# A change to a kernel

A Trainium2 kernel in raw Bass. Each change is traced through the code before it is run; then its result is given, and at the end why.

## The inputs

From the reference program:

~~~python
kernel_name = 'mk_adaln_ffn_d1_seqx_r4_7f282e'
_drawn_inputs = setup_inputs
def setup_inputs(seed: int=0):
    np.random.seed(seed)
    _w = jnp.asarray
    def _rec_inputs():
        import jax
        import jax.numpy as jnp
        _rk = jax.random.key(seed)
        x = -7.109e-05 + 0.9999 * jax.random.normal(jax.random.fold_in(_rk, 1), (32, 64, 1024), jnp.float32)
        _lenS = 64 - jax.random.randint(jax.random.fold_in(_rk, 7), (32,), 0, max(1, 64 // 4) + 1, jnp.int32)
        _lenS2 = 64 - jax.random.randint(jax.random.fold_in(_rk, 8), (32,), 0, max(1, 64 // 4) + 1, jnp.int32)
        itok_B_0_15 = jax.random.randint(jax.random.fold_in(_rk, 11), (32,), 0, 16, jnp.int32)
        return (x, itok_B_0_15)
    x, itok_B_0_15 = _rec_inputs()
    def _L0_cond_setup():
        import jax, jax.numpy as jnp
        import numpy as np
        B, C, T = (64, 64, 1024)
        S, D = (16, 64)
        key = jax.random.key(seed)
        k1, k2, k3 = jax.random.split(key, 3)
        x = jax.random.normal(k1, (B, C, T), dtype=jnp.float32)
        condition = jax.random.randint(k2, (B,), 0, S, dtype=jnp.int64)
        bound = float(np.sqrt(6.0 / C))
        weights = jax.random.uniform(k3, (S, C, D), dtype=jnp.float32, minval=-bound, maxval=bound)
        return {'x': x, 'condition': condition, 'weights': weights}
    _L0_cond_all = _L0_cond_setup()
    _L0_cond_in = {k: v for k, v in _L0_cond_all.items() if k in ('weights',)}
    del _L0_cond_all
    def _L0_ffn_setup():
        import jax, jax.numpy as jnp
        import numpy as np
        B, S, D, F = (4, 512, 1024, 4096)
        key = jax.random.key(seed)
        k = jax.random.split(key, 5)
        scale_in = 1.0 / np.sqrt(D)
        scale_out = 1.0 / np.sqrt(F)
        return {'input': jax.random.normal(k[0], (B, S, D), dtype=jnp.float32), 'inter_w': jax.random.normal(k[1], (D, F), dtype=jnp.float32) * scale_in, 'inter_b': jax.random.normal(k[2], (F,), dtype=jnp.float32) * 0.02, 'output_w': jax.random.normal(k[3], (F, D), dtype=jnp.float32) * scale_out, 'output_b': jax.random.normal(k[4], (D,), dtype=jnp.float32) * 0.02}
    _L0_ffn_all = _L0_ffn_setup()
    _L0_ffn_in = {k: v for k, v in _L0_ffn_all.items() if k in ('inter_w', 'inter_b', 'output_w', 'output_b')}
    del _L0_ffn_all
    return {'x': x, 'itok_B_0_15': itok_B_0_15, 'L0_cond_weights': _L0_cond_in['weights'], 'L0_ffn_inter_w': _L0_ffn_in['inter_w'], 'L0_ffn_inter_b': _L0_ffn_in['inter_b'], 'L0_ffn_output_w': _L0_ffn_in['output_w'], 'L0_ffn_output_b': _L0_ffn_in['output_b']}
def setup_inputs(seed=0):
    import zlib
    import numpy as np
    out = dict(_drawn_inputs(seed))
    spreads = {}
    factors = {'L0_ffn_inter_b': 5.585, 'L0_ffn_output_b': 3.976}
    for name, (base, spread) in spreads.items():
        noise = np.random.default_rng([zlib.crc32(name.encode()), seed]).standard_normal(out[name].shape)
        drawn = base * np.exp(spread * noise) if base else spread * noise
        out[name] = jnp.asarray(drawn.astype(out[name].dtype))
    for name, factor in factors.items():
        out[name] = (out[name] * factor).astype(out[name].dtype)
    return out
~~~

## The kernel

This version passes the check below.

~~~python
from contextlib import ExitStack
import concourse.bass as bass
from concourse import mybir
F32 = mybir.dt.float32
F32R = mybir.dt.float32r
I32 = mybir.dt.int32
ALU = mybir.AluOpType
ACT = mybir.ActivationFunctionType
P = 128
BANK = 512
KIB = 1024
BASE = 1152
PRODUCTS = 7
FRESH = (0, 1, 5)
ROLE = (0, 1, 0, 1, 0, 1, 0)
def build(nc, x, itok, cond_w, w1, b1, w2, b2, out):
    B, C, D = x.shape
    SETS = cond_w.shape[0]
    F = w1.shape[1]
    PER = P // C
    PASSES = 2
    TILES = B // PER // PASSES
    KB = D // P
    KH = KB // 2
    GROUP = 512
    NG = F // GROUP
    PAIRS = 2 * NG
    CHUNKS = 2 * PRODUCTS
    S1STEPS = NG * CHUNKS
    S2STEPS = PAIRS * PRODUCTS
    STEPS = S1STEPS + S2STEPS
    RING = 3
    LAG = 5
    WARM = 15
    HRING = 4
    TB = 4
    assert (PER, TILES, KB, NG, PASSES) == (2, 8, 8, 8, 2)
    x_tok = x.rearrange("(h j s) c t -> h (s c) j t", h=PASSES, s=PER)
    out_tok = out.rearrange("(h j s) c t -> h (s c) j t", h=PASSES, s=PER)
    cond_sets = cond_w.rearrange("s c d -> c s d")
    w1_v = w1.rearrange("(k p) f -> p k f", p=P)
    w2_v = w2.rearrange("(g k b p) d -> k b p g d", k=2, b=2, p=P)
    h_mem = nc.dram_tensor("h_mem", [PASSES, PRODUCTS, NG, P, 2 * BANK], F32, kind="Internal").ap()
    y_raw_mem = nc.dram_tensor("y_raw_mem", [KH, P, 4, BANK], F32, kind="Internal").ap()
    y_mem = nc.dram_tensor("y_mem", [PRODUCTS, P, 2, KH, BANK], F32, kind="Internal").ap()
    with ExitStack() as ctx:
        def at(name, kib, shape, dt=F32):
            return nc.alloc_sbuf_tensor_at(name, [P, *shape], dt, offset=BASE + int(kib * KIB))
        def sem(name):
            return ctx.enter_context(nc.semaphore(name))
        W11 = at("W11", 0, [PAIRS, BANK])
        W12 = at("W12", 32, [PAIRS, BANK])
        W22 = at("W22", 64, [PAIRS, BANK])
        W21 = at("W21", 96, [PAIRS, BANK])
        y = [at(f"y{i}", 16 * i, [2, KH, BANK], F32R) for i in range(PRODUCTS)]
        y_whole = {i: at(f"y_whole{i}", 16 * i + 8, [KH, BANK]) for i in (2, 3, 4, 5, 6)}
        b11 = t1_y = y_whole[2]
        b22 = y_whole[3]
        b12 = t3_y = y_whole[4]
        b21 = y_whole[5]
        t2_y = t4_y = y_whole[6]
        w1_raw = [at("w1_raw0", 112, [KB, GROUP]), at("w1_raw1", 128, [KB, GROUP])]
        c11, c12, c22, c21 = (at(n, 144 + 4 * i, [2, BANK]) for i, n in enumerate(("c11", "c12", "c22", "c21")))
        acc = at("acc", 128, [TILES, D])
        x1 = [at(f"x1_{j}", k, [D]) for j, k in enumerate((128, 132, 136, 140, 156, 216, 200, 184))]
        lhs = [at(f"lhs{i}", 160 + 4 * i, [2, BANK], F32R) for i in range(RING)]
        rhs = [at(f"rhs{i}", 172 + 4 * i, [2, BANK], F32R) for i in range(RING)]
        s4_w, s1_w, s2_w = (at(n, 172 + 4 * i, [KH, 2 * P]) for i, n in enumerate(("s4_w", "s1_w", "s2_w")))
        x0 = at("x0", 172, [TILES, D])
        y1_stage = [at(f"y1_stage{i}", 188 + 4 * i, [KB, P]) for i in range(2)]
        h_raw = [at(f"h_raw{i}", 184 + 4 * i, [2, BANK]) for i in range(HRING)]
        hs1, hs2, hs3, hs4 = (at(f"hs{i + 1}", 200 + 4 * i, [2, BANK]) for i in range(4))
        y1_in = at("y1_in", 184, [4, BANK])
        y1_out = [at(f"y1_out{i}", 192 + 4 * i, [2, BANK], F32R) for i in range(2)]
        cond_all = at("cond_all", 204, [SETS, C])[0:C]
        wdiag = at("wdiag", 208, [PASSES * TILES, P])
        b2_all = at("b2_all", 216, [D])
        b1_rows = at("b1_rows", 220, [P])
        b1_col = at("b1_col", 220.5, [F // P])
        ident = at("ident", 220.75, [F // P])
        itok_sb = at("itok_sb", 221, [B], I32)
        ones = at("ones", 96, [2 * P])
        table_ahead = at("table_ahead", 221.25, [8])
        ps = ctx.enter_context(nc.psum_tensor("ps", [P, 8, BANK], F32))
        itok_in = sem("itok_in")
        cond_in = sem("cond_in")
        b1_in = sem("b1_in")
        b2_in = sem("b2_in")
        x0_in = [sem(f"x0_in{j}") for j in range(TILES)]
        x0_half = sem("x0_half")
        x1_in = [sem(f"x1_in{j}") for j in range(TILES)]
        x_in = [sem(f"x_in{j}") for j in range(TILES)]
        w1_in = [[sem(f"w1_in{i}{k}") for k in range(2)] for i in range(2)]
        w2_in = {q: [sem(f"w2_in{q}{i}") for i in range(2)] for q in ("11", "12", "22", "21")}
        h_in = [sem(f"h_in{i}") for i in range(HRING)]
        y1_staged = [sem(f"y1_staged{i}") for i in range(2)]
        y1_back = sem("y1_back")
        y1_kept = [sem(f"y1_kept{i}") for i in range(2)]
        y_in = [sem(f"y_in{i}") for i in range(PRODUCTS)]
        c11_kept, c21_kept, c22_kept = sem("c11_kept"), sem("c21_kept"), sem("c22_kept")
        hs_kept = [sem(f"hs_kept{i + 1}") for i in range(4)]
        out_kept = [sem(f"out_kept{i}") for i in range(5)]
        out_done = sem("out_done")
        ones_made = sem("ones_made")
        wdiag_zero = sem("wdiag_zero")
        picked = [sem(f"picked_{e}") for e in ("pool", "act", "dve")]
        picked1 = sem("picked1")
        ident_zero = sem("ident_zero")
        ident_made = sem("ident_made")
        s_made = [sem(f"s_made{i + 1}") for i in range(4)]
        t_made = [sem(f"t_made{i + 1}") for i in range(4)]
        b1_turned = sem("b1_turned")
        cond_done = sem("cond_done")
        cond1_done = sem("cond1_done")
        step_done = sem("step_done")
        tile_done = sem("tile_done")
        kept_act = sem("kept_act")
        y1_taken = sem("y1_taken")
        y_hi = sem("y_hi")
        lhs_hi = sem("lhs_hi")
        rhs_hi = sem("rhs_hi")
        s1_copied = sem("s1_copied")
        p5_copied = sem("p5_copied")
        s2_copied = sem("s2_copied")
        c11_gelu, c12_gelu, c21_gelu, c22_gelu = (sem(f"{n}_gelu") for n in ("c11", "c12", "c21", "c22"))
        y1_hi = sem("y1_hi")
        b1_ready = sem("b1_ready")
        kept_dve = sem("kept_dve")
        y_t = sem("y_t")
        y_split = sem("y_split")
        lhs_lo = sem("lhs_lo")
        rhs_lo = sem("rhs_lo")
        c11_added, c12_added, c22_added = (sem(f"{n}_added") for n in ("c11", "c12", "c22"))
        hs_made = [sem(f"hs_made{i + 1}") for i in range(4)]
        b2_added = sem("b2_added")
        acc_added = sem("acc_added")
        y1_t = sem("y1_t")
        y1_split = sem("y1_split")
        block = ctx.enter_context(nc.Block())
        def blk(b):
            return slice(b * P, (b + 1) * P)
        def step1(h, g, c):
            return h * STEPS + g * CHUNKS + c
        def step2(h, j, q=0):
            return h * STEPS + S1STEPS + j * PAIRS + q
        def rhs_n(h, j, q=0):
            return h * S2STEPS + j * PAIRS + q
        def pair_of(j, q):
            return (q + PAIRS // 2) % PAIRS if j == PRODUCTS - 1 else q
        def bank1(h, g, role, p):
            return 4 * ((g + h) % 2) + 2 * role + p
        def bank2(h, j, tb):
            return 4 * ((ROLE[j] + h) % 2) + tb
        def w1_part(h, g, c):
            i, p = divmod(c, 2)
            raw = w1_raw[g % 2]
            lo, hi = slice(p * P, (p + 1) * P), slice((2 + p) * P, (3 + p) * P)
            return (raw[:, 0:KH, lo], s1_w[:, :, lo], s2_w[:, :, lo], s4_w[:, :, lo],
                    raw[:, 0:KH, hi], raw[:, KH:KB, lo], raw[:, KH:KB, hi])[i]
        def split1(s, part):
            return lhs[s % RING][:, part, :].rearrange("p (k f) -> p k f", k=KH)
        def w2_part(j, q):
            return (W11, W11, W11, W22, W12, W21, W21)[j][:, pair_of(j, q), :]
        def h_part(j, q):
            n = j * NG + q // 2
            return n % HRING, h_raw[n % HRING][:, q % 2, :]
        def y1_item(g, c):
            slot = 6 * (g - 1) + c // 2 - 1
            kb, i = divmod(slot, PRODUCTS + 2)
            return kb * PRODUCTS + i - 2 if 0 < g < NG - 1 and c in range(2, CHUNKS, 2) and i >= 2 else None
        BEHIND = (1, 1, 3, 3, 5, 5, 7, 9)
        def pick(engine, i):
            j, s = divmod(i, PER)
            which = engine.value_load(itok_sb[0:1, i:i + 1], min_val=0, max_val=SETS - 1)
            rows = slice(s * C, (s + 1) * C)
            return wdiag[rows, j:j + 1, rows], cond_all[:, bass.ds(which, 1), :]
        QUARTER = ((0, 0), (1, 1), (0, 1), (0, 1), (1, 1), (0, 0), (1, 0))
        @block.sync
        def _(sp):
            def load_w1(h, g):
                i = g % 2
                n = h * NG + g
                if n >= 2 and g >= 2:
                    sp.wait_ge(lhs_lo, step1(h, g - 2, CHUNKS))
                for k in range(2):
                    sp.dma_start(w1_raw[i][:, k * KH:(k + 1) * KH, :],
                                 w1_v[:, k * KH:(k + 1) * KH, g * GROUP:(g + 1) * GROUP]).then_inc(w1_in[i][k], 16)
            def keep(h, product, g, tile, done):
                sp.dma_start(h_mem[h, product, g], tile[:].rearrange("p b t -> p (b t)")).then_inc(done, 16)
            def keep_rest(h, g):
                n = h * NG + g + 1
                sp.wait_ge(hs_made[0], n)
                keep(h, 1, g, hs1, hs_kept[0])
                sp.wait_ge(c11_gelu, 2 * n)
                keep(h, 0, g, c11, c11_kept)
                if g == NG - 1:
                    load_h(h, HRING)
                if (h, g) == (0, 0):
                    for i in range(2):
                        sp.wait_ge(y1_staged[i], 32 * TB)
                    sp.dma_start(y1_in[:], y_raw_mem[0]).then_inc(y1_back, 16)
                sp.wait_ge(hs_made[2], n)
                keep(h, 4, g, hs3, hs_kept[2])
                sp.wait_ge(c21_gelu, 2 * n)
                keep(h, 5, g, c21, c21_kept)
                if g == NG - 1:
                    load_h(h, HRING + 1)
                sp.wait_ge(hs_made[1], n)
                keep(h, 2, g, hs2, hs_kept[1])
                sp.wait_ge(hs_made[3], n)
                keep(h, 3, g, hs4, hs_kept[3])
            def load_h(h, n):
                j, i = divmod(n, NG)
                g = (i + NG // 2) % NG if j == PRODUCTS - 1 else i
                kept = (c11_kept, hs_kept[0], hs_kept[1], hs_kept[3], hs_kept[2], c21_kept, c22_kept)[j]
                sp.wait_ge(kept, 16 * (h * NG + g + 1))
                if n >= HRING:
                    sp.wait_ge(lhs_lo, step2(h, 0, 2 * (n - HRING) + 2))
                elif h > 0:
                    sp.wait_ge(lhs_lo, step2(h - 1, PRODUCTS))
                else:
                    sp.wait_ge(y1_kept[n % 2], 16 * KH * PRODUCTS // 2)
                sp.dma_start(h_raw[n % HRING][:].rearrange("p b t -> p (b t)"), h_mem[h, j, g]).then_inc(h_in[n % HRING], 16)
            def load_w2(q, half):
                k, n = int(q[0]) - 1, int(q[1]) - 1
                tile = {"11": W11, "12": W12, "22": W22, "21": W21}[q]
                for b in range(2):
                    gs = slice(half * NG // 2, (half + 1) * NG // 2)
                    pairs = slice(half * NG + b, (half + 1) * NG, 2)
                    sp.dma_start(tile[:, pairs, :], w2_v[k, b][:, gs, n * BANK:(n + 1) * BANK]).then_inc(w2_in[q][half], 16)
            def keep_y1(item):
                kb, i = divmod(item, PRODUCTS)
                sp.wait_ge(y1_split, item + 1)
                sp.dma_start(y_mem[i][:, :, kb, :], y1_out[item % 2][:].bitcast(F32)).then_inc(y1_kept[item % 2], 16)
                if i == PRODUCTS - 1 and kb + 1 < KH:
                    sp.dma_start(y1_in[:], y_raw_mem[kb + 1]).then_inc(y1_back, 16)
            def load_x(h, j):
                sp.dma_start(acc[:, j, :], x_tok[h, :, j, :]).then_inc(x_in[j], 16)
            def store(h, j, done):
                m, n = QUARTER[j]
                cols = slice(n * BANK, (n + 1) * BANK)
                sp.dma_start(out_tok[h, :, 4 * m:4 * m + 4, cols], acc[:, 4 * m:4 * m + 4, cols]).then_inc(done, 16)
            def load_y(i):
                sp.dma_start(y[i][:].bitcast(F32), y_mem[i]).then_inc(y_in[i], 16)
            sp.dma_start(cond_all[:, 0:SETS // 2], cond_sets[:, 0:SETS // 2]).then_inc(cond_in, 16)
            sp.dma_start(x0[:, 0, 0:BANK], x_tok[0, :, 0, 0:BANK]).then_inc(x0_half, 16)
            sp.dma_start(x0[:, 0, BANK:D], x_tok[0, :, 0, BANK:D]).then_inc(x0_in[0], 16)
            for j in range(1, TILES):
                sp.dma_start(x0[:, j, :], x_tok[0, :, j, :]).then_inc(x0_in[j], 16)
            load_w1(0, 0)
            for j in range(TILES):
                if j == TILES - 2:
                    sp.wait_ge(cond_done, 2 * KB)
                sp.dma_start(x1[j][:], x_tok[1, :, j, :]).then_inc(x1_in[j], 16)
            for j in range(TILES):
                sp.wait_ge(y1_taken, 2 * (j + 1))
                n, cols = j // TB, blk(j % TB)
                for k in range(2):
                    sp.dma_start(y_raw_mem[:, :, 2 * k + n, cols].rearrange("k p t -> p k t"),
                                 y1_stage[j % 2][:, k * KH:(k + 1) * KH, :]).then_inc(y1_staged[j % 2], 16)
                if j == TB:
                    load_w1(0, 1)
            for h in range(PASSES):
                for g in range(NG):
                    if g + 1 < NG and (h, g) != (0, 0):
                        if (h, g) == (1, 0):
                            sp.wait_ge(out_kept[0], 16)
                            sp.wait_ge(out_kept[1], 16)
                        load_w1(h, g + 1)
                    if g > 0:
                        keep_rest(h, g - 1)
                    if (h, g) == (0, 2):
                        sp.dma_start(b2_all[:], b2.partition_broadcast(P)).then_inc(b2_in, 16)
                    if h == 0:
                        for c in range(CHUNKS):
                            if y1_item(g, c) is not None:
                                keep_y1(y1_item(g, c))
                    if g == NG - 1:
                        for n in range(HRING):
                            load_h(h, n)
                        sp.wait_ge(step_done, step1(h, g, 4))
                        for half in range(2):
                            load_w2("11", half)
                        sp.wait_ge(step_done, step1(h, g, 8))
                        for half in range(2):
                            load_w2("12", half)
                    sp.wait_ge(c22_gelu, 2 * (h * NG + g + 1))
                    keep(h, 6, g, c22, c22_kept)
                keep_rest(h, NG - 1)
                for n in range(HRING + 2, PRODUCTS * NG):
                    load_h(h, n)
                    if n == 6:
                        sp.wait_ge(lhs_lo, step1(h, NG - 1, CHUNKS))
                        for j in range(TB):
                            load_x(h, j)
                    if n == 7:
                        sp.wait_ge(c11_kept, 16 * (h + 1) * NG)
                        sp.wait_ge(c21_kept, 16 * (h + 1) * NG)
                        sp.wait_ge(c22_kept, 16 * (h + 1) * NG)
                        sp.wait_ge(hs_made[3], (h + 1) * NG)
                        for j in range(TB, TILES):
                            load_x(h, j)
                    if n == 8:
                        sp.wait_ge(step_done, step1(h, NG - 1, 12))
                        for half in range(2):
                            load_w2("22", half)
                    if n == 12:
                        sp.wait_ge(step_done, step1(h, NG - 1, CHUNKS))
                        for half in range(2):
                            load_w2("21", half)
                    if h == 0:
                        if n == 44:
                            sp.wait_ge(t_made[2], PAIRS)
                            sp.wait_ge(rhs_lo, rhs_n(h, 4))
                            load_y(4)
                            load_y(5)
                        if n == 46:
                            sp.wait_ge(rhs_lo, rhs_n(h, 5))
                            load_y(2)
                            load_y(3)
                        if n == 52:
                            sp.wait_ge(t_made[3], PAIRS)
                            load_y(0)
                            load_y(1)
                    if n == 45:
                        sp.wait_ge(b2_added, (h + 1) * TILES)
                        sp.wait_ge(acc_added, (h * PRODUCTS + 4) * 2)
                        store(h, 3, out_kept[0] if h == 0 else out_done)
                    if n == 47:
                        sp.wait_ge(acc_added, (h * PRODUCTS + 5) * 2)
                        store(h, 4, out_kept[2] if h == 0 else out_done)
                    if n == 54:
                        sp.wait_ge(acc_added, (h * PRODUCTS + 6) * 2)
                        store(h, 5, out_kept[1] if h == 0 else out_done)
                if h == 0:
                    sp.wait_ge(rhs_lo, rhs_n(h, 6, PAIRS // 2))
                    load_w1(1, 0)
                    m, n = QUARTER[6]
                    cols = slice(n * BANK, (n + 1) * BANK)
                    for u in range(2):
                        sp.wait_ge(acc_added, PRODUCTS * 2 - 1 + u)
                        rows = slice(4 * m + 2 * u, 4 * m + 2 * u + 2)
                        sp.dma_start(out_tok[0, :, rows, cols], acc[:, rows, cols]).then_inc(out_kept[3 + u], 16)
                    load_y(6)
            m, n = QUARTER[6]
            for tb in range(TB):
                sp.wait_ge(acc_added, (2 * PRODUCTS - 1) * 2 + tb + 1)
                cols = slice(n * BANK, (n + 1) * BANK)
                sp.dma_start(out_tok[1, :, 4 * m + tb, cols], acc[:, 4 * m + tb, cols]).then_inc(out_done, 16)
            for i in range(5):
                sp.wait_ge(out_kept[i], 16)
            sp.wait_ge(out_done, 16 * (3 + TB))
        @block.gpsimd
        def _(pool):
            pool.dma_start(itok_sb[0:1], itok.rearrange("(o b) -> o b", o=1)).then_inc(itok_in, 16)
            nc.gpsimd.memset(wdiag[0:C, :, C:P], 0.0).then_inc(wdiag_zero, 1)
            nc.gpsimd.memset(wdiag[C:P, :, 0:C], 0.0).then_inc(wdiag_zero, 1)
            nc.gpsimd.memset(ident[0:F // P], 0.0).then_inc(ident_zero, 1)
            pool.wait_ge(ident_zero, 1)
            nc.gpsimd.affine_select(out=ident[0:F // P], in_=ident[0:F // P], compare_op=ALU.not_equal, fill=1.0, base=0,
                                    pattern=[[-1, F // P]], channel_multiplier=1).then_inc(ident_made, 1)
            pool.wait_ge(itok_in, 16)
            pool.wait_ge(cond_in, 32)
            for i in range(0, TILES * PER, 3):
                to, of = pick(pool, i)
                nc.gpsimd.tensor_copy(to, of).then_inc(picked[0], 1)
            pool.wait_ge(picked[0], 6)
            def picks1(first_j, end_j):
                for i in range((TILES + first_j) * PER, (TILES + end_j) * PER):
                    to, of = pick(pool, i)
                    nc.gpsimd.tensor_copy(to, of).then_inc(picked1, 1)
                pool.wait_ge(picked1, end_j * PER)
            picks1(0, TILES)
            for h in range(PASSES):
                for g in range(NG):
                    n = h * NG + g
                    raw = w1_raw[g % 2]
                    a11, a12 = raw[:, 0:KH, 0:2 * P], raw[:, KH:KB, 0:2 * P]
                    a21, a22 = raw[:, 0:KH, 2 * P:4 * P], raw[:, KH:KB, 2 * P:4 * P]
                    for k in range(2):
                        pool.wait_ge(w1_in[g % 2][k], 16 * (n // 2 + 1))
                    if g > 0:
                        pool.wait_ge(lhs_lo, step1(h, g - 1, 4))
                    elif h > 0:
                        pool.wait_ge(step_done, step2(h - 1, PRODUCTS, -2))
                    else:
                        pool.wait_ge(cond_done, KB)
                        pool.wait_ge(lhs_lo, 2)
                    nc.gpsimd.tensor_tensor(s1_w[:], a21, a22, ALU.add).then_inc(s_made[0], 1)
                    if g > 0:
                        pool.wait_ge(lhs_lo, step1(h, g - 1, 6))
                    elif h > 0:
                        pool.wait_ge(step_done, step2(h - 1, PRODUCTS, -1))
                    else:
                        pool.wait_ge(lhs_lo, 4)
                    pool.wait_ge(s_made[0], n + 1)
                    nc.gpsimd.tensor_tensor(s2_w[:], s1_w[:], a11, ALU.subtract).then_inc(s_made[1], 1)
                    if g > 0:
                        pool.wait_ge(lhs_lo, step1(h, g - 1, 8))
                    elif h > 0:
                        pool.wait_ge(step_done, step2(h - 1, PRODUCTS))
                    else:
                        pool.wait_ge(lhs_lo, 6)
                    pool.wait_ge(s_made[1], n + 1)
                    nc.gpsimd.tensor_tensor(s4_w[:], a12, s2_w[:], ALU.subtract).then_inc(s_made[3], 1)
                    nc.gpsimd.tensor_tensor(a21, a11, a21, ALU.subtract).then_inc(s_made[2], 1)
        @block.tensor
        def _(pe):
            def cond(n):
                for j in range(n * TB, (n + 1) * TB):
                    pe.wait_ge(x0_in[j] if j else x0_half, 16)
                    for e in range(3):
                        pe.wait_ge(picked[e], len(range(e, PER * (j + 1), 3)))
                    for kb in range(KB):
                        if j == 0 and kb == KH:
                            pe.wait_ge(x0_in[0], 16)
                        if j == TB:
                            pe.wait_ge(kept_dve if kb % 2 else kept_act, kb // 2 + 1)
                        last = nc.tensor.matmul(ps[:, kb, blk(j - n * TB)], x0[:, j, blk(kb)], wdiag[:, j, :],
                                                start=True, stop=True)
                        if j == n * TB + TB - 1:
                            last.then_inc(cond_done, 1)
            def cond1(j):
                pe.wait_ge(x1_in[j], 16)
                pe.wait_ge(picked1, PER * (j + 1))
                if j == 1:
                    pe.wait_ge(b1_ready, 1)
                if j < 2:
                    pe.wait_ge(kept_act, KB)
                    pe.wait_ge(kept_dve, KB)
                else:
                    pe.wait_ge(y1_taken, 2 * (j - 1))
                for kb in range(KB):
                    last = nc.tensor.matmul(ps[:, 4 + 2 * (j % 2) + kb // KH, blk(kb % KH)], x1[j][:, blk(kb)],
                                            wdiag[:, TILES + j, :], start=True, stop=True)
                    if kb % KH == KH - 1:
                        last.then_inc(cond1_done, 1)
            def turn_b1():
                pe.wait_ge(b1_in, 16)
                pe.wait_ge(ident_made, 1)
                pe.wait_ge(kept_dve, KB)
                nc.tensor.matmul(ps[:, 7, 0:F // P], b1_rows[0:F // P], ident[0:F // P],
                                 start=True, stop=True).then_inc(b1_turned, 1)
            def first(h, g, c):
                i, p = divmod(c, 2)
                s, n = step1(h, g, c), h * NG + g
                bank = bank1(h, g, ROLE[i], p)
                if i == 0 and g >= 2:
                    pe.wait_ge(c21_gelu, 2 * (n - 2) + p + 1)
                elif i == 0 and h > 0:
                    pe.wait_ge(acc_added, (PRODUCTS if g else PRODUCTS - 1) * 2)
                elif i == 0 and g == 0:
                    pe.wait_ge(kept_dve if p else kept_act, KH + 1)
                elif i == 0:
                    pe.wait_ge(y1_taken, 2 * TILES)
                if i == 1 and h == 0 and g == 0:
                    pe.wait_ge(kept_dve if p else kept_act, KH + 2)
                if i == 1 and g >= 2:
                    pe.wait_ge(c11_added, 2 * (n - 2) + p + 1)
                if i == 2:
                    pe.wait_ge(s1_copied, 2 * n + p + 1)
                if i == 3:
                    pe.wait_ge(p5_copied, 2 * n + p + 1)
                if i == 4:
                    pe.wait_ge(s2_copied, 2 * n + p + 1)
                if i == 5:
                    pe.wait_ge(c12_added, 2 * n + p + 1)
                if i == 6:
                    pe.wait_ge(c22_added, 2 * n + p + 1)
                if g == 0 and p == 0:
                    if h > 0:
                        pe.wait_ge(y_in[i], 16)
                pe.wait_ge(lhs_lo, s + 1)
                hi, lo = split1(s, 0), split1(s, 1)
                for k in range(KH):
                    if (h, g, p) == (0, 0, 0) and k % 2 == 0:
                        pe.wait_ge(y_split, 2 * i + k // 2 + 1)
                    for u, (w, part) in enumerate(((hi, 0), (hi, 1), (lo, 0))):
                        last = nc.tensor.matmul(ps[:, bank, :], w[:, k, :], y[i][:, part, k, :],
                                                start=(i in FRESH and k == 0 and u == 0),
                                                stop=(k == KH - 1 and u == 2), skip_group_check=True)
                last.then_inc(step_done, 1)
            def second(h, j, q):
                s, r = step2(h, j, q), (j * PAIRS + q) % RING
                pe.wait_ge(lhs_lo, s + 1)
                pe.wait_ge(rhs_lo, rhs_n(h, j, q) + 1)
                for tb in range(TB):
                    if q == 0 and j >= 2 and tb % 2 == 0:
                        pe.wait_ge(acc_added, (h * PRODUCTS + j - 2) * 2 + tb // 2 + 1)
                    if q == 0 and j < 2 and tb == 0:
                        pe.wait_ge(c21_gelu, 2 * (h * NG + NG - 1 + j))
                        pe.wait_ge(c11_added, 2 * (h * NG + NG - 1 + j))
                    width = BANK if (h, j) != (PASSES - 1, PRODUCTS - 1) else BANK // 2 if q < PAIRS // 2 else BANK // 4
                    for u, (a, w) in enumerate(((0, 0), (0, 1), (1, 0))):
                        for n in range(0, BANK, width):
                            cols = slice(n, n + width)
                            last = nc.tensor.matmul(ps[:, bank2(h, j, tb), cols], lhs[s % RING][:, a, blk(tb)], rhs[r][:, w, cols],
                                                    start=(j in FRESH and q == 0 and u == 0),
                                                    stop=(q == PAIRS - 1 and u == 2), skip_group_check=True)
                    if step2(h, j, q) == PASSES * STEPS - 1:
                        last.then_inc(tile_done, 1)
                if step2(h, j, q) < PASSES * STEPS - 1:
                    last.then_inc(step_done, 1)
            pe.wait_ge(ones_made, 1)
            for i in range(WARM):
                nc.tensor.matmul(ps[:, i % 2, 0:P], ones[:, 0:P], ones[:, P:2 * P], start=True, stop=True)
            pe.wait_ge(wdiag_zero, 2)
            for n in range(2):
                cond(n)
            for h in range(PASSES):
                for g in range(NG):
                    for c in range(CHUNKS):
                        first(h, g, c)
                        if (h, g, c) == (0, 0, 0):
                            turn_b1()
                        if (h, g) == (0, 0):
                            for j in range(TILES):
                                if BEHIND[j] == c:
                                    cond1(j)
                for j in range(PRODUCTS):
                    for q in range(PAIRS):
                        second(h, j, q)
        @block.scalar
        def _(act):
            def y_keep(n):
                for kb in range(0, KB, 2):
                    act.wait_ge(cond_done, n * KB + kb + 1)
                    to = ((b11, b12), (b21, b22))[kb // KH][n]
                    nc.scalar.activation(to[:, kb % KH, :], ps[:, kb, :], ACT.Copy).then_inc(kept_act, 1)
            def y1_take(j):
                for k in range(2):
                    act.wait_ge(cond1_done, 2 * j + k + 1)
                    if j >= 2 and k == 0:
                        act.wait_ge(y1_staged[j % 2], 32 * (j // 2))
                    nc.scalar.activation(y1_stage[j % 2][:, k * KH:(k + 1) * KH, :].rearrange("p k t -> p (k t)"),
                                         ps[:, 4 + 2 * (j % 2) + k, :], ACT.Copy).then_inc(y1_taken, 1)
            def y_high(i):
                for u in range(2):
                    if i in (0, 3, 5):
                        act.wait_ge(kept_act, {0: u + 1, 3: KB, 5: KB}[i])
                        act.wait_ge(kept_dve, {0: u + 1, 3: KB, 5: KB}[i])
                    else:
                        act.wait_ge(y_t, 2 * (0, 1, 2, 0, 3, 0, 4)[i] + u - 1)
                    whole = (b11, t1_y, t2_y, b22, t3_y, b21, t4_y)[i]
                    half = slice(2 * u, 2 * u + 2)
                    nc.scalar.activation(y[i][:, 0, half, :], whole[:, half, :], ACT.Copy).then_inc(y_hi, 1)
            def high1(h, g, c):
                i, p = divmod(c, 2)
                s, n = step1(h, g, c), h * NG + g
                if s >= RING:
                    act.wait_ge(step_done, s - RING + 1)
                if i in (0, 5, 6):
                    act.wait_ge(w1_in[g % 2][i != 0], 16 * (n // 2 + 1))
                else:
                    act.wait_ge(s_made[(None, 0, 1, 3, 2)[i]], n + 1)
                nc.scalar.activation(split1(s, 0), w1_part(h, g, c), ACT.Copy).then_inc(lhs_hi, 1)
            def copy1(h, g, c, p, to, copied):
                act.wait_ge(step_done, step1(h, g, c) + 1)
                role = ROLE[c // 2]
                nc.scalar.activation(to[:, p, :], ps[:, bank1(h, g, role, p), :], ACT.Copy).then_inc(copied, 1)
            def gelu(g, m, p, tile, of, made):
                nc.scalar.activation(tile[:, p, :], of, ACT.Gelu_apprx_tanh,
                                     bias=b1_col[:, 4 * g + 2 * m + p:4 * g + 2 * m + p + 1]).then_inc(made, 1)
            def gelu_c11(h, g, p):
                act.wait_ge(c11_added, 2 * (h * NG + g) + p + 1)
                gelu(g, 0, p, c11, c11[:, p, :], c11_gelu)
            def gelu_c21(h, g, p):
                n = h * NG + g
                act.wait_ge(step_done, step1(h, g, 12 + p) + 1)
                if g > 0 and p == 0:
                    act.wait_ge(c21_kept, 16 * n)
                    act.wait_ge(hs_made[3], n)
                gelu(g, 1, p, c21, ps[:, bank1(h, g, 0, p), :], c21_gelu)
            def trail(h, g, c):
                if c == 0:
                    gelu_c11(h, g, 0)
                if c == 1:
                    gelu_c11(h, g, 1)
                    gelu_c21(h, g, 0)
                if c == 2:
                    gelu_c21(h, g, 1)
            def within(h, g, c):
                n = h * NG + g
                if c in (4, 5):
                    p = c - 4
                    if g > 0 and p == 0:
                        act.wait_ge(c11_kept, 16 * n)
                        act.wait_ge(hs_made[1], n)
                    if (h, g, p) == (1, 0, 0):
                        act.wait_ge(out_kept[2], 16)
                        act.wait_ge(out_kept[3], 16)
                    copy1(h, g, p, p, c11, s1_copied)
                if c in (6, 7):
                    p = c - 6
                    if g > 0 and p == 0:
                        act.wait_ge(c22_kept, 16 * n)
                    if (h, g, p) == (1, 0, 0):
                        act.wait_ge(out_kept[4], 16)
                    copy1(h, g, 2 + p, p, c22, p5_copied)
                if c in (8, 9):
                    copy1(h, g, c - 4, c - 8, c12, s2_copied)
                if c in (10, 11):
                    p = c - 10
                    act.wait_ge(c12_added, 2 * n + p + 1)
                    gelu(g, 0, p, c12, c12[:, p, :], c12_gelu)
                if c in (12, 13):
                    p = c - 12
                    act.wait_ge(c22_added, 2 * n + p + 1)
                    gelu(g, 1, p, c22, c22[:, p, :], c22_gelu)
            def high2(h, j, q):
                s, r = step2(h, j, q), (j * PAIRS + q) % RING
                pair = pair_of(j, q)
                half = pair * 2 // PAIRS
                slot, of = h_part(j, q)
                act.wait_ge(step_done, s - RING + 1)
                act.wait_ge(h_in[slot], 16 * ((h * PRODUCTS * NG + j * NG + q // 2) // HRING + 1))
                nc.scalar.activation(lhs[s % RING][:, 0, :], of, ACT.Copy).then_inc(lhs_hi, 1)
                if j == 0:
                    act.wait_ge(w2_in["11"][half], 32 * (h + 1))
                elif j == 3:
                    act.wait_ge(w2_in["22"][half], 32 * (h + 1))
                elif j == 5:
                    act.wait_ge(w2_in["21"][half], 32 * (h + 1))
                else:
                    act.wait_ge(t_made[{1: 0, 2: 1, 4: 2, 6: 3}[j]], h * PAIRS + pair + 1)
                nc.scalar.activation(rhs[r][:, 0, :], w2_part(j, q), ACT.Copy).then_inc(rhs_hi, 1)
            def y1_high(kb, i):
                item = kb * PRODUCTS + i
                if i == 0:
                    act.wait_ge(y1_back, 16 * (kb + 1))
                if i in (1, 2, 4, 6):
                    act.wait_ge(y1_t, 4 * kb + {1: 1, 2: 2, 4: 3, 6: 4}[i])
                if item >= 2:
                    act.wait_ge(y1_kept[item % 2], 16 * (item // 2))
                nc.scalar.activation(y1_out[item % 2][:, 0, :], y1_in[:, (0, 0, 0, 3, 1, 2, 2)[i], :], ACT.Copy).then_inc(y1_hi, 1)
            act.dma_start(cond_all[:, SETS // 2:SETS], cond_sets[:, SETS // 2:SETS]).then_inc(cond_in, 16)
            act.dma_start(b1_rows[0:F // P], b1.rearrange("(a p) -> a p", p=P)).then_inc(b1_in, 16)
            act.wait_ge(ident_made, 1)
            nc.scalar.activation(table_ahead[0:F // P, 0:1], ident[0:F // P, 0:1], ACT.Gelu_apprx_tanh)
            act.wait_ge(itok_in, 16)
            act.wait_ge(cond_in, 32)
            for i in range(1, TILES * PER, 3):
                to, of = pick(act, i)
                nc.scalar.activation(to, of, ACT.Copy).then_inc(picked[1], 1)
            y_keep(0)
            y_high(0)
            high1(0, 0, 0)
            high1(0, 0, 1)
            y_keep(1)
            y_high(1)
            for h in range(PASSES):
                for g in range(NG):
                    for c in range(CHUNKS):
                        if (h, g) != (0, 0) or c >= 2:
                            high1(h, g, c)
                        if (h, g) == (0, 0) and c in (3, 5, 7, 8, 10):
                            y_high({3: 2, 5: 3, 7: 4, 8: 5, 10: 6}[c])
                        if (h, g) == (0, 0):
                            for j in range(TILES):
                                if BEHIND[j] + 3 == c:
                                    y1_take(j)
                        if g > 0:
                            trail(h, g - 1, c)
                        within(h, g, c)
                        if h == 0 and y1_item(g, c) is not None:
                            y1_high(*divmod(y1_item(g, c), PRODUCTS))
                for j in range(PRODUCTS):
                    for q in range(PAIRS):
                        high2(h, j, q)
                        if j == 0:
                            trail(h, NG - 1, q)
        @block.vector
        def _(dve):
            def y_keep(n):
                for kb in range(1, KB, 2):
                    dve.wait_ge(cond_done, n * KB + kb + 1)
                    to = ((b11, b12), (b21, b22))[kb // KH][n]
                    nc.vector.tensor_copy(to[:, kb % KH, :], ps[:, kb, :]).then_inc(kept_dve, 1)
            def y_low(i):
                whole = (b11, t1_y, t2_y, b22, t3_y, b21, t4_y)[i]
                for u in range(2):
                    dve.wait_ge(y_hi, 2 * i + u + 1)
                    half = slice(2 * u, 2 * u + 2)
                    nc.vector.tensor_tensor(y[i][:, 1, half, :], whole[:, half, :], y[i][:, 0, half, :].bitcast(F32),
                                            ALU.subtract).then_inc(y_split, 1)
            def y_sum(to, a, b):
                for u in range(2):
                    half = slice(2 * u, 2 * u + 2)
                    nc.vector.tensor_tensor(to[:, half], a[:, half], b[:, half], ALU.subtract).then_inc(y_t, 1)
            def low1(h, g, c):
                s = step1(h, g, c)
                dve.wait_ge(lhs_hi, s + 1)
                nc.vector.tensor_tensor(split1(s, 1), w1_part(h, g, c), split1(s, 0).bitcast(F32),
                                        ALU.subtract).then_inc(lhs_lo, 1)
            def add1(h, g, c, p, tile, added):
                dve.wait_ge(step_done, step1(h, g, c) + 1)
                bank = bank1(h, g, ROLE[c // 2], p)
                nc.vector.tensor_tensor(tile[:, p, :], ps[:, bank, :], tile[:, p, :], ALU.add).then_inc(added, 1)
            def add_c11(h, g, p):
                dve.wait_ge(s1_copied, 2 * (h * NG + g) + p + 1)
                add1(h, g, 10 + p, p, c11, c11_added)
            def combine(to, a, b, op, made):
                nc.vector.tensor_tensor(to[:], a[:], b[:], op).then_inc(made, 1)
            def trail(h, g, c):
                n = h * NG + g + 1
                if c == 0:
                    add_c11(h, g, 1)
                    dve.wait_ge(c12_gelu, 2 * n)
                    dve.wait_ge(c22_gelu, 2 * n)
                    if n > 1:
                        dve.wait_ge(hs_kept[0], 16 * (n - 1))
                    combine(hs1, c12, c22, ALU.add, hs_made[0])
                if c == 2:
                    dve.wait_ge(c11_gelu, 2 * n)
                    if n > 1:
                        dve.wait_ge(hs_kept[2], 16 * (n - 1))
                    combine(hs3, c11, c12, ALU.subtract, hs_made[2])
                if c == 3:
                    dve.wait_ge(hs_made[0], n)
                    if n > 1:
                        dve.wait_ge(hs_kept[1], 16 * (n - 1))
                    combine(hs2, hs1, c11, ALU.subtract, hs_made[1])
                if c == 4:
                    dve.wait_ge(c21_gelu, 2 * n)
                    dve.wait_ge(hs_made[1], n)
                    if n > 1:
                        dve.wait_ge(hs_kept[3], 16 * (n - 1))
                    combine(hs4, c21, hs2, ALU.subtract, hs_made[3])
            def within(h, g, c):
                n = h * NG + g
                if c in (9, 10):
                    p = c - 9
                    dve.wait_ge(s2_copied, 2 * n + p + 1)
                    add1(h, g, 6 + p, p, c12, c12_added)
                if c in (11, 12):
                    p = c - 11
                    dve.wait_ge(p5_copied, 2 * n + p + 1)
                    add1(h, g, 8 + p, p, c22, c22_added)
                if c == 13:
                    add_c11(h, g, 0)
            def low2(h, j, q):
                s, r = step2(h, j, q), (j * PAIRS + q) % RING
                slot, of = h_part(j, q)
                dve.wait_ge(lhs_hi, s + 1)
                nc.vector.tensor_tensor(lhs[s % RING][:, 1, :], of, lhs[s % RING][:, 0, :].bitcast(F32),
                                        ALU.subtract).then_inc(lhs_lo, 1)
                dve.wait_ge(rhs_hi, rhs_n(h, j, q) + 1)
                nc.vector.tensor_tensor(rhs[r][:, 1, :], w2_part(j, q), rhs[r][:, 0, :].bitcast(F32),
                                        ALU.subtract).then_inc(rhs_lo, 1)
            def add2(h, j, u, tiles):
                m, n = QUARTER[j]
                if step2(h, j, PAIRS) == PASSES * STEPS:
                    dve.wait_ge(tile_done, (u + 1) * tiles)
                else:
                    dve.wait_ge(step_done, step2(h, j, PAIRS))
                if j < 2 and u == 0:
                    for i in range(TILES):
                        dve.wait_ge(x_in[i], 16 * (h + 1))
                rows = slice(4 * m + u * tiles, 4 * m + (u + 1) * tiles)
                banks = slice(bank2(h, j, u * tiles), bank2(h, j, u * tiles) + tiles)
                cols = slice(n * BANK, (n + 1) * BANK)
                nc.vector.tensor_tensor(acc[:, rows, cols], ps[:, banks, :], acc[:, rows, cols],
                                        ALU.add).then_inc(acc_added, 1)
            def add_b2(h, j):
                nc.vector.tensor_tensor(acc[:, j, :], acc[:, j, :], b2_all[:], ALU.add).then_inc(b2_added, 1)
            def combine_w2(h, n, pair):
                if n == 0:
                    dve.wait_ge(w2_in["12"][pair * 2 // PAIRS], 32 * (h + 1))
                if n == 1:
                    dve.wait_ge(w2_in["22"][pair * 2 // PAIRS], 32 * (h + 1))
                to, a, b = ((W11, W12, W11), (W11, W22, W11), (W12, W22, W12), (W21, W21, W11))[n]
                nc.vector.tensor_tensor(to[:, pair], a[:, pair], b[:, pair], ALU.subtract).then_inc(t_made[n], 1)
            def y1_sum(kb, n):
                to, a, b = ((0, 1, 0), (0, 3, 0), (1, 3, 1), (2, 2, 0))[n]
                if n == 0:
                    dve.wait_ge(y1_back, 16 * (kb + 1))
                if n in (1, 3):
                    dve.wait_ge(y1_t, 4 * kb + (1 if n == 1 else 3))
                nc.vector.tensor_tensor(y1_in[:, to, :], y1_in[:, a, :], y1_in[:, b, :], ALU.subtract).then_inc(y1_t, 1)
            def y1_low(kb, i):
                item = kb * PRODUCTS + i
                dve.wait_ge(y1_hi, item + 1)
                o = y1_out[item % 2]
                nc.vector.tensor_tensor(o[:, 1, :], y1_in[:, (0, 0, 0, 3, 1, 2, 2)[i], :], o[:, 0, :].bitcast(F32),
                                        ALU.subtract).then_inc(y1_split, 1)
            nc.vector.memset(ones[:], 1.0).then_inc(ones_made, 1)
            dve.wait_ge(itok_in, 16)
            dve.wait_ge(cond_in, 32)
            for i in range(2, TILES * PER, 3):
                to, of = pick(dve, i)
                nc.vector.tensor_copy(to, of).then_inc(picked[2], 1)
            y_keep(0)
            y_low(0)
            low1(0, 0, 0)
            low1(0, 0, 1)
            y_keep(1)
            dve.wait_ge(kept_act, KB)
            dve.wait_ge(kept_dve, KB)
            y_sum(t1_y, b12, b11)
            dve.wait_ge(b1_turned, 1)
            nc.vector.tensor_copy(b1_col[:], ps[:, 7, 0:F // P]).then_inc(b1_ready, 1)
            y_low(1)
            for h in range(PASSES):
                for g in range(NG):
                    for c in range(CHUNKS):
                        if (h, g) != (0, 0) or c >= 2:
                            low1(h, g, c)
                        if (h, g) == (0, 0):
                            if c == 3:
                                y_sum(t2_y, b22, t1_y)
                                y_low(2)
                            if c == 5:
                                y_sum(t3_y, b22, b12)
                                y_low(3)
                            if c == 7:
                                y_low(4)
                                y_sum(t4_y, b21, t2_y)
                            if c in (9, 11):
                                y_low({9: 5, 11: 6}[c])
                        if g > 0:
                            trail(h, g - 1, c)
                        if (h, g) == (1, 0) and c == 1:
                            add2(0, 6, 0, 2)
                            add2(0, 6, 1, 2)
                        within(h, g, c)
                        if h == 0 and y1_item(g, c + 1) is not None:
                            kb, i = divmod(y1_item(g, c + 1), PRODUCTS)
                            if i in (1, 2, 4, 6):
                                y1_sum(kb, {1: 0, 2: 1, 4: 2, 6: 3}[i])
                        if h == 0 and y1_item(g, c) is not None:
                            y1_low(*divmod(y1_item(g, c), PRODUCTS))
                for j in range(PRODUCTS):
                    for q in range(PAIRS):
                        low2(h, j, q)
                        if j == 0:
                            trail(h, NG - 1, q)
                        done = j * PAIRS + q - LAG
                        if 0 <= done < 3 * PAIRS:
                            combine_w2(h, done // PAIRS, done % PAIRS)
                        if 0 <= done + LAG - 2 - 5 * PAIRS < PAIRS:
                            combine_w2(h, 3, done + LAG - 2 - 5 * PAIRS)
                        if j > 0 and q in (2, 3):
                            add2(h, j - 1, q - 2, 2)
                        if j == 3 and q >= 8:
                            if q == 8:
                                dve.wait_ge(b2_in, 16)
                            add_b2(h, q - 8)
            for tb in range(TB):
                add2(1, 6, tb, 1)
_INS = ["x", "itok_B_0_15", "L0_cond_weights", "L0_ffn_inter_w", "L0_ffn_inter_b", "L0_ffn_output_w", "L0_ffn_output_b"]
def kernel(**inputs):
    import numpy as _np
    import concourse.bacc as _bacc
    from concourse import mybir as _mybir
    from concourse.bass_utils import run_bass_kernel_spmd as _run
    nc = _bacc.Bacc("TRN2", target_bir_lowering=False, num_devices=1, dynamic_dma_scratch_size=1024)
    arrays, args = {}, []
    for name in _INS:
        a = _np.ascontiguousarray(inputs[name])
        arrays[f"in_{name}_dram"] = a
        args.append(nc.dram_tensor(f"in_{name}_dram", a.shape, _mybir.dt.from_np(a.dtype), kind="ExternalInput").ap())
    out = nc.dram_tensor("out_dram", arrays["in_x_dram"].shape, F32, kind="ExternalOutput").ap()
    build(nc, *args, out)
    r = _run(nc, [arrays], core_ids=[0])
    return r.results[0]["out_dram"]
~~~

## The check

Each version is built for the chip and then run in the instruction-level simulator with its race detector on. The run must end, and the outputs must be finite and agree with the reference within bounds. A version can fail by a data race, a semaphore race, a deadlock, NaN or inf, wrong values, a read of memory that it has not written, or a refusal by the build. The simulator fills memory that was never written with NaN and refuses most reads of bytes that still belong to an earlier tile. The race detector takes semaphore waits and drains, with what follows from them, as order. Queue order serves between TensorE's matmuls and transposes, except in the row-tile case below; on another engine it does not order a compute instruction's write after an earlier compute instruction's read, whatever the distance. It also counts as data races, when nothing orders them, two engines on one PSUM bank and 32-partition quadrant, reads included; two matmuls from different row tiles of one tiling mode into one bank and quadrant; and two Pool instructions in which different Q7 cores both read or both write the same 16 partitions, the cores being counted from each operand's start partition. A wait on an engine's compute instruction covers its earlier compute instructions. Most reads of SBUF or PSUM bytes last written under another tensor's name are refused, padding included.

## Change 1, to the kernel above

~~~diff
--- before.py
+++ after.py
@@ -114,6 +114,7 @@
         cond1_done = sem("cond1_done")
         step_done = sem("step_done")
         tile_done = sem("tile_done")
+        upper_done, lower_done = sem("upper_done"), sem("lower_done")
         kept_act = sem("kept_act")
         y1_taken = sem("y1_taken")
         y_hi = sem("y_hi")
@@ -490,17 +491,41 @@
                     if q == 0 and j < 2 and tb == 0:
                         pe.wait_ge(c21_gelu, 2 * (h * NG + NG - 1 + j))
                         pe.wait_ge(c11_added, 2 * (h * NG + NG - 1 + j))
-                    width = BANK if (h, j) != (PASSES - 1, PRODUCTS - 1) else BANK // 2 if q < PAIRS // 2 else BANK // 4
                     for u, (a, w) in enumerate(((0, 0), (0, 1), (1, 0))):
-                        for n in range(0, BANK, width):
-                            cols = slice(n, n + width)
-                            last = nc.tensor.matmul(ps[:, bank2(h, j, tb), cols], lhs[s % RING][:, a, blk(tb)], rhs[r][:, w, cols],
-                                                    start=(j in FRESH and q == 0 and u == 0),
-                                                    stop=(q == PAIRS - 1 and u == 2), skip_group_check=True)
+                        last = nc.tensor.matmul(ps[:, bank2(h, j, tb), :], lhs[s % RING][:, a, blk(tb)], rhs[r][:, w, :],
+                                                start=(j in FRESH and q == 0 and u == 0),
+                                                stop=(q == PAIRS - 1 and u == 2), skip_group_check=True)
                     if step2(h, j, q) == PASSES * STEPS - 1:
                         last.then_inc(tile_done, 1)
                 if step2(h, j, q) < PASSES * STEPS - 1:
                     last.then_inc(step_done, 1)
+            def second_by_rows(h, j, q):
+                s, r = step2(h, j, q), (j * PAIRS + q) % RING
+                assert j not in FRESH and j >= 2
+                pe.wait_ge(lhs_lo, s + 1)
+                pe.wait_ge(rhs_lo, rhs_n(h, j, q) + 1)
+                if q == 0:
+                    pe.wait_ge(acc_added, (h * PRODUCTS + j - 1) * 2)
+                for tb in range(TB):
+                    n = q * TB + tb
+                    if n >= 2:
+                        pe.wait_ge(upper_done, n - 1)
+                    if tb >= 2:
+                        pe.wait_ge(lower_done, q * (TB - 1) + tb - 1)
+                    elif tb == 1 and q > 0:
+                        pe.wait_ge(step_done, s)
+                    elif q > 0:
+                        pe.wait_ge(lower_done, q * (TB - 1))
+                    for u, (a, w) in enumerate(((0, 0), (0, 1), (1, 0))):
+                        for half, of in ((0, tb), (1, (tb + TB // 2) % TB)):
+                            rows = slice(half * P // 2, (half + 1) * P // 2)
+                            last = nc.tensor.matmul(ps[:, bank2(h, j, of), :], lhs[s % RING][rows, a, blk(of)], rhs[r][rows, w, :],
+                                                    start=False, stop=(q == PAIRS - 1 and u == 2),
+                                                    skip_group_check=True)
+                            if u == 2 and half == 0:
+                                last.then_inc(upper_done, 1)
+                            elif u == 2:
+                                last.then_inc(lower_done if tb < TB - 1 else step_done, 1)
             pe.wait_ge(ones_made, 1)
             for i in range(WARM):
                 nc.tensor.matmul(ps[:, i % 2, 0:P], ones[:, 0:P], ones[:, P:2 * P], start=True, stop=True)
@@ -519,7 +544,10 @@
                                     cond1(j)
                 for j in range(PRODUCTS):
                     for q in range(PAIRS):
-                        second(h, j, q)
+                        if (h, j) == (1, 3):
+                            second_by_rows(h, j, q)
+                        else:
+                            second(h, j, q)
         @block.scalar
         def _(act):
             def y_keep(n):
~~~

### Trace

1. The hunks.
- Hunk 1 adds the semaphores `upper_done` and `lower_done`.
- Hunk 2a removes `width` and the column loop from `second`. Each (tb, u) becomes one matmul over a whole bank; only (h, j) = (1, 6) changes.
- Hunk 2b adds `second_by_rows`: matmuls over 64 partitions of `lhs[s % RING]` and `rhs[r]` into `ps[:, bank2(h, j, of), :]`. It waits on `lhs_lo`, `rhs_lo`, `acc_added`, `upper_done`, `lower_done` and `step_done`, and increments the last three.
- Hunk 3 calls it for (h, j) = (1, 3).

2. Hunk 2a. For (1, 6), 6 is not in `FRESH`, so `start` is False before and after. The output of 512 fp32 columns fills one bank, and the sums per column are unchanged. `last` still carries `tile_done` once per tb. No wait is removed.

3. Numbers for (1, 3). STEPS = 112 + 112 = 224, and s = 224 + 112 + 48 + q = 384 + q. `ROLE[3]` = 1, so `bank2` = 4·((1+1) % 2) + of, banks 0 to 3. Half 0 reads partitions 0–63 and writes bank tb. Half 1 reads partitions 64–127 and writes bank (tb + 2) % 4. Both write all 128 PSUM partitions. The Trainium skill (TensorE: Matmul & The Clock Gate) states that the row position follows the operands' start partition at 0/32/64/96. Both operands share `rows`, so the two halves are legal, distinct row tiles.

4. Values. Per q, every bank receives half 0 once and half 1 once, each with `blk(of)` matching its bank and all three hi/lo terms. Banks 0–3 hold product j = 1, opened with `start=True` at q = 0, u = 0 over whole banks, so the written bits are set and `start=False` adds. `stop` is set twice per bank at q = 15; the Trainium skill (PSUM — Partial Sum Buffer) says the last flag has no observable effect. The sum is complete.

5. Counting. With n = 4q + tb, `upper_done` reaches n + 1 after half 0 of trip n. `lower_done` reaches 3q + tb + 1 after half 1 for tb = 0, 1, 2. `step_done` reaches s + 1 after half 1 at tb = 3, once per step, as `high2` and `add2` expect.

6. Does each half wait for the other tile's last write to its bank? Half 1 of trip n writes the bank that half 0 wrote at n − 2, and the reverse.
- Half 1: `wait_ge(upper_done, n - 1)` is the count after half 0 of n − 2. n = 2 waits 1, n = 63 waits 62.
- Half 0, tb = 2 and 3: the earlier writer is half 1 at tb − 2, count 3q + tb − 1, which is the wait. q = 0 gives 1, 2; q = 15 gives 46, 47.
- Half 0, tb = 0, q > 0: the writer is half 1 at (q − 1, 2), count 3(q − 1) + 3 = 3q, matching `q * (TB - 1)`.
- Half 0, tb = 1, q > 0: the writer is half 1 at (q − 1, 3), which brings `step_done` to s. The wait is `step_done, s`; q = 1 waits 385.
Inside one tb the halves use banks two apart. Every awaited increment is issued earlier on the same queue, so nothing deadlocks, and each semaphore has TensorE as its only producer.

7. Entry. At q = 0 the wait is `acc_added` ≥ (7 + 2)·2 = 18. Pass 0 gives 14; `add2(1, 0, ·)` gives 15, 16; `add2(1, 1, ·)` gives 17, 18. These last two read banks 0–3 after `step_done` ≥ `step2(1, 1, 16)`, so the full-array writes of j = 1 and the VectorE reads are both ordered before. VectorE issues them at j = 2, q = 2, 3, needing nothing from j = 3. Covered.

8. Reuse of the operand slots. `high2` overwrites `lhs[s % RING][:, 0, :]`, all 128 partitions, after `step_done` ≥ s − 2, which is the increment on half 1, u = 2, tb = 3 of step s − 3. Half 0 of that step reads partitions 0–63 of the slot. Its reads at tb = 0, 1 are ordered by the `upper_done` waits at tb = 2, 3, which precede the incrementing matmul. Its reads at tb = 2, 3 are awaited only at tb = 0, 1 of the next step. Does the increment cover them? The check's rule is "A wait on an engine's compute instruction covers its earlier compute instructions", and the TensorE page states that matmuls start and end in program order, so one increment on the last tile is sound. The six matmuls of half 0 are earlier on the queue, so the wait covers them. The exception for row tiles belongs to queue order between TensorE instructions; here ScalarE holds a semaphore wait. `low2` follows through `lhs_hi` and `rhs_hi`.

9. Does that rule make step 6 consistent? Under it each wait covers everything before its instruction, so the waits of step 6 are more than sufficient.

10. Exit through VectorE. `add2(1, 3, u, 2)` waits `step_done` ≥ `step2(1, 3, 16)` = 400, the increment on the very last row-tiled matmul (half 1, tb = 3, q = 15, bank 1). Half 0's final writes to banks 2 and 3 come earlier on the queue and fall under the same rule as step 8.

11. Exit on TensorE. j = 4 has `ROLE` 0, banks 4–7, disjoint from the tiled writes still in flight. Its waits on `acc_added` are (7 + 2)·2 + 1 = 19 and 20, from `add2(1, 2, ·)`, unchanged. j = 5 returns to banks 0–3 with `start=True`, waiting `acc_added` ≥ 21 at tb = 0 and 22 at tb = 2. These come from `add2(1, 3, ·)`, behind the 400 wait, so all tiled writes are ordered before. At entry, j = 2 writes banks 4–7 while the first tiled matmuls write banks 0–3.

12. Build. Two more semaphores join roughly 130, under the 256 on the core, of which some are reserved. `upper_done` ends at 64 and `lower_done` at 48. No SBUF or PSUM is added. The operands keep dtype float32r at contraction 64. Whether the builder takes that dtype in a row tile, the Trainium skill does not say. Up to three waits precede one matmul; `first` already stacks several, and each is a plain wait.

13. Weighing. The values are complete (step 4), every cross-tile write to a shared bank has a wait with the exact count (step 6), and entry and exit are closed (steps 7, 10, 11). The riskiest access is half 0 at tb = 2, 3, whose own increment is not awaited before ScalarE's overwrite and VectorE's read. It is closed by `last.then_inc(... step_done, 1)` on the later matmul together with `act.wait_ge(step_done, s - RING + 1)` and `dve.wait_ge(step_done, step2(h, j, PAIRS))`. A detector that tracked completion per row tile would report a data race there. The stated rule points the other way, so the version is expected to pass.

Verdict before the run: it passes the check (chance of passing: 66 in 100).

### Result

The version passed the check. It also gave the right result on a Trainium2 chip.

## Why change 1 passed

A near version failed with a data race:

~~~text
PsumBankConflict: PSUM bank conflict (core 0): PE WRITE(ps) and the earlier PE WRITE(ps) both use PSUM bank 2, partitions 0-31, and nothing orders them: the earlier instruction is PE instruction #4758 and engine PE is only synchronized with PE instructions through #4728. PSUM collision: two Tensor Engine matmuls from different row tiles (stationary operands at SBUF partitions 64 and 0, tiling mode 64x128) write the same PSUM bank quadrant (partitions 0-127 and 0-127) without ordering. The PE array runs different row tiles of one tiling mode concurrently; on trn2 this is NRT error 1004 (PSUM_COLLISION) at 4 or more fp32 columns per matmul and silently wrong sums at 1-2 columns.
[cut]
~~~

From that version to this one:

~~~diff
--- before.py
+++ after.py
@@ -115,4 +115,5 @@
         step_done = sem("step_done")
         tile_done = sem("tile_done")
+        upper_done, lower_done = sem("upper_done"), sem("lower_done")
         kept_act = sem("kept_act")
         y1_taken = sem("y1_taken")
@@ -507,12 +508,23 @@
                     pe.wait_ge(acc_added, (h * PRODUCTS + j - 1) * 2)
                 for tb in range(TB):
+                    n = q * TB + tb
+                    if n >= 2:
+                        pe.wait_ge(upper_done, n - 1)
+                    if tb >= 2:
+                        pe.wait_ge(lower_done, q * (TB - 1) + tb - 1)
+                    elif tb == 1 and q > 0:
+                        pe.wait_ge(step_done, s)
+                    elif q > 0:
+                        pe.wait_ge(lower_done, q * (TB - 1))
                     for u, (a, w) in enumerate(((0, 0), (0, 1), (1, 0))):
-                        for half in range(2):
+                        for half, of in ((0, tb), (1, (tb + TB // 2) % TB)):
                             rows = slice(half * P // 2, (half + 1) * P // 2)
-                            of = (tb + half * TB // 2) % TB
                             last = nc.tensor.matmul(ps[:, bank2(h, j, of), :], lhs[s % RING][rows, a, blk(of)], rhs[r][rows, w, :],
-                                                    start=False, stop=(q == PAIRS - 1 and u == 2 and half != (of < TB // 2)),
+                                                    start=False, stop=(q == PAIRS - 1 and u == 2),
                                                     skip_group_check=True)
-                last.then_inc(step_done, 1)
+                            if u == 2 and half == 0:
+                                last.then_inc(upper_done, 1)
+                            elif u == 2:
+                                last.then_inc(lower_done if tb < TB - 1 else step_done, 1)
             pe.wait_ge(ones_made, 1)
             for i in range(WARM):
~~~

The risk lay in `second_by_rows`, where two row tiles (partitions 0–63 and 64–127) write the same banks two trips apart. The deciding rule is in the Trainium skill (PSUM — Partial Sum Buffer): different row tiles must not write one bank at once, and software must order them. The check's rules agree: TensorE queue order does not serve between matmuls from different row tiles of one tiling mode into one bank and quadrant.

The near version had the same bank offset of two but no wait between tb trips. Its message names bank 2, "stationary operands at SBUF partitions 64 and 0". This is likely half 1 at tb = 0, then half 0 at tb = 2, within one step.

Here `pe.wait_ge(lower_done, q * (TB - 1) + tb - 1)` orders that pair: 1 at q = 0, tb = 2, the count raised by half 1 at tb = 0. `step_done, s` and `lower_done, q * (TB - 1)` carry half 0 across steps.

For half 1, `pe.wait_ge(upper_done, n - 1)` names half 0's write at n − 2. The half-1 wait of the same trip is on the next matmul issued, so under "A wait on an engine's compute instruction covers its earlier compute instructions" it covers that write too. Dropping `upper_done` is not run.

Message and skill page agree on error 1004. The chip run also gave the right result.

The trace in hindsight. Step 6 decided it: its counts (1, 62; 1, 2, 46, 47; 3q; 385) hold and close the bank 2 conflict of the near version.

Step 12 counts loosely in "roughly 130": the kernel declares 121 semaphores, 123 with the two added, still under the 256 on the core, of which some are reserved. Step 12 is false in "Up to three waits precede one matmul": at tb = 0 with q > 0 there are four, on `lhs_lo`, `rhs_lo`, `upper_done` and `lower_done`; nothing in the verdict hangs on it.

The pass settles three doubts. The builder takes float32r at contraction 64, which step 12 left open. The detector lets the `step_done` wait cover half 0's earlier matmuls, as steps 8 and 10 argued and step 13 held open. The written bits of banks 0–3 survive from j = 1, as step 4 said.

To carry over. When a change splits a matmul into row tiles that take turns on the same PSUM banks, list for each tile's write the other tile's last write to that bank. Check that a TensorE semaphore wait reaches that write's count, within a step and across the step boundary.
